# A change to a kernel

A Trainium2 kernel in Tile for eight cores. Each change is traced through the code before it is run; then its result is given, and at the end why.

## The inputs

From the reference program:

~~~python
kernel_name = 'mk_prb_d1_jaxref_r4_11a978'
~~~

The reference program's inputs, by name, type and shape, before any split over the cores:

~~~text
L0_attn_x: bfloat16 [1, 4096, 256]
L0_attn_wq: bfloat16 [256, 256]
L0_attn_wk: bfloat16 [256, 256]
L0_attn_wv: bfloat16 [256, 256]
L0_attn_wgq: bfloat16 [256, 128]
L0_attn_wgk: bfloat16 [256, 128]
L0_attn_wgv: bfloat16 [256, 128]
L0_attn_r_out_w: bfloat16 [128, 256]
L0_attn_gate_local_w: bfloat16 [16, 16]
L0_attn_gate_remote_w: bfloat16 [16, 16]
L0_attn_w_out: bfloat16 [256, 256]
L0_ffn_Wr: bfloat16 [8, 256]
L0_ffn_W1: bfloat16 [8, 1024, 256]
L0_ffn_W2: bfloat16 [8, 256, 1024]
L0_ffn_W3: bfloat16 [8, 1024, 256]
~~~

## The kernel

This version passes the check below.

~~~python
from contextlib import ExitStack
import numpy as np
import ml_dtypes
import concourse.bass as bass
from concourse import mybir
from concourse.libnrt import PhysicalAddress
from concourse.replica_groups import get_dma_mask_from_physical, logical_to_physical_core_id
G = [list(range(8))]
BF = mybir.dt.bfloat16
F32 = mybir.dt.float32
F16 = mybir.dt.float16
AF = mybir.ActivationFunctionType
OP = mybir.AluOpType
AX = mybir.AxisListType
C = 112
NE = 7
def input_shard_spec():
    s = ("core_a", "core_b", "hbm")
    return {
        "L0_ffn_W1": (None, s, None),
        "L0_ffn_W3": (None, s, None),
        "L0_ffn_W2": (None, s, None),
    }
def _consts():
    bf = ml_dtypes.bfloat16
    p = np.arange(128)[:, None]
    f = np.arange(128)[None, :]
    ident = (p == f).astype(np.float32)
    tri = (p <= f).astype(np.float32)
    ones = np.ones((128, 128), np.float32)
    poolm = np.zeros((128, 2), np.float32)
    poolm[:64, 0] = 1 / 64
    poolm[64:, 1] = 1 / 64
    i = np.arange(64)[None, :]
    band = ((p > i) & (p <= i + 64)).astype(np.float32)
    band2 = np.concatenate([band, band], 1)
    cb = np.concatenate([ident, tri, ones, band2, poolm], 1).astype(bf)
    tab = np.zeros((8, 128, 128 + 512), np.float32)
    t = np.arange(512)[None, :]
    for r in range(8):
        b0 = band2.copy()
        if r == 0:
            b0[:64] = 0
        tab[r, :, :128] = b0
        tab[r, :, 128:] = (p % 64) <= (r * 8 + t // 64)
    cf = np.zeros((128, 46), np.float32)
    cf[:, 0] = 0.25 * ((np.arange(128) % 32) < 16)
    cf[:, 1] = 0.25 * ((np.arange(128) % 32) >= 16)
    cf[:, 2:2 + NE] = np.arange(128)[:, None] + C * np.arange(NE)[None, :]
    cf[:, 9:37] = np.tile(7 - np.arange(7), 4)[None, :]
    cf[:, 37] = -0.5
    cf[:, 38:46] = (np.arange(128)[:, None] // 16) == np.arange(8)[None, :]
    return cb, tab.astype(bf), cf
def kernel(tc, ins, outs):
    nc = tc.nc
    out = outs[0]
    V, A, P_, T = nc.vector, nc.scalar, nc.gpsimd, nc.tensor
    x = ins["L0_attn_x"][0]
    cb, tab, cf = _consts()
    cb_d = nc.inline_tensor(cb, name="cb_d")
    tab_d = nc.inline_tensor(tab, name="tab_d")
    cf_d = nc.inline_tensor(cf, name="cf_d")
    pid = nc.sync.partition_id()
    with tc.sbuf_pool(name="sb", bufs=1) as sb, tc.sbuf_pool(name="wk", bufs=2) as wk, \
            tc.psum_pool(name="ps", bufs=6) as pp, tc.psum_pool(name="pa", bufs=1) as pa:
        def ps(shape=(128, 512), dt=F32):
            return pp.tile(list(shape), dt, name="psb", tag="ps")
        cbt = sb.tile([128, cb.shape[1]], BF, name="cbt")
        nc.scalar.dma_start(out=cbt[:], in_=cb_d[:, :])
        ident, tri, ones, band, poolm = cbt[:, 0:128], cbt[:, 128:256], cbt[:, 256:384], cbt[:, 384:512], cbt[:, 512:514]
        w13 = sb.tile([128, 2, 8, 256], BF, name="w13", tag="sA")
        w2 = sb.tile([128, 2, 1024], BF, name="w2", tag="sB")
        W1d, W3d = ins["L0_ffn_W1"], ins["L0_ffn_W3"]
        W2d = ins["L0_ffn_W2"][:, :, :].rearrange("e d f -> (e d) f").rearrange("(g p) f -> p g f", p=128)
        xb = sb.tile([128, 4, 256], BF, name="xb")
        xh = sb.tile([64, 256], BF, name="xh")
        wts = {}
        def wload(eng, nm):
            d = ins["L0_attn_" + nm]
            t = sb.tile([128, 2, d.shape[1]], BF, name="t_" + nm)
            eng.dma_start(out=t[:], in_=d[:, :].rearrange("(k p) n -> p k n", p=128))
            wts[nm] = t
        nc.scalar.dma_start(out=w13[:, 0, 0], in_=W1d[0])
        nc.scalar.dma_start(out=w13[:, 1, 0], in_=W3d[0])
        nc.scalar.dma_start(out=w2[:, 0], in_=W2d[:, 0])
        nc.sync.dma_start(out=xb[:], in_=x[bass.ds(pid * 512, 512), :].rearrange("(j p) d -> p j d", p=128))
        nc.sync.dma_start(out=xh[:], in_=x[bass.ds((pid * 512 + 4032) % 4096, 64), :])
        cft = sb.tile([128, cf.shape[1]], F32, name="cft")
        nc.gpsimd.dma_start(out=cft[:], in_=cf_d[:, :])
        wr = sb.tile([8, 256], BF, name="wr")
        nc.gpsimd.dma_start(out=wr[:], in_=ins["L0_ffn_Wr"][:, :])
        wload(nc.gpsimd, "wq")
        wload(nc.sync, "wk")
        nc.sync.dma_start(out=w13[:, 0, 1:4], in_=W1d[1:4].rearrange("e f d -> f e d"))
        nc.sync.dma_start(out=w13[:, 1, 1:4], in_=W3d[1:4].rearrange("e f d -> f e d"))
        wload(nc.sync, "wv")
        tabt = sb.tile([128, 640], BF, name="tabt")
        nc.sync.dma_start(out=tabt[:], in_=tab_d[bass.ds(pid, 1), :, :].rearrange("o p f -> p (o f)"))
        lmask = tabt[:, 128:640]
        gw = sb.tile([128, 2, 2], BF, name="gw")
        with nc.allow_non_contiguous_dma(reason="tiny gate columns"):
            for i, nm in enumerate(("gate_local_w", "gate_remote_w")):
                nc.sync.dma_start(out=gw[:, i, :], in_=ins["L0_attn_" + nm][:, :].rearrange("(k h) d -> (h d) k", k=2))
        for k in range(2):
            nc.sync.dma_start(out=w13[:, k, 4:8], in_=(W1d, W3d)[k][4:8].rearrange("e f d -> f e d"))
        nc.sync.dma_start(out=w2[:, 1], in_=W2d[:, 1])
        for nm in ("wgq", "wgk", "wgv", "w_out"):
            wload(nc.sync, nm)
        rout = sb.tile([128, 256], BF, name="rout")
        nc.sync.dma_start(out=rout[:], in_=ins["L0_attn_r_out_w"][:, :])
        st = sb.tile([128, 5, 6], F32, name="st")
        mv = sb.tile([128, 5, 2], F32, name="mv")
        rs = sb.tile([128, 5], F32, name="rs")
        nh = sb.tile([128, 5], F32, name="nh")
        P_.memset(nh[:], -0.5)
        P_.memset(mv[:], 1.0)
        P_.tensor_tensor(rs[:], mv[:, :, 1], nh[:], OP.pow)
        mine = [sb.tile([128, 768], BF, name=f"mine{e}") for e in range(8)]
        wall = [sb.tile([128, 8, 768], BF, name=f"wall{e}") for e in range(8)]
        pl_mine = sb.tile([128, 2, 8], BF, name="pl_mine")
        pl_all = sb.tile([128, 8, 16], BF, name="pl_all")
        es = ExitStack()
        cc = es.enter_context(tc.collective(replica_groups=G, shared_outs=[pl_all[:]] + [w[:] for w in wall], sems=9))
        def w13T(e, evac):
            t = ps((128, 512), BF)
            for b in range(2):
                T.transpose(t[:, b * 128:(b + 1) * 128], w13[:, 0, e, b * 128:(b + 1) * 128], ident)
                T.transpose(t[:, 256 + b * 128:384 + b * 128], w13[:, 1, e, b * 128:(b + 1) * 128], ident)
            evac(mine[e][:, 0:512], t[:])
        def w2T(g, evac):
            t = ps((128, 8, 4, 32), BF)
            for f in range(8):
                T.transpose(t[:, f].rearrange("p e d -> p (e d)"), w2[:, g, f * 128:(f + 1) * 128], ident)
            for i in range(4):
                evac(mine[g * 4 + i][:, 512:768].rearrange("p (f d) -> p f d", d=32), t[:, :, i, :])
        def send(e):
            cc.remote_dma_broadcast_einops(wall[e][:], mine[e][:], remote_sem=cc.sems[e], repeat="R p f -> S p R f")
        def w2v(e, f):
            return wall[e][:, :, 512 + f * 32:544 + f * 32]
        io16 = sb.tile([128, C * NE], F16, name="io16")
        P_.iota(io16[:], [[1, C * NE]], base=0, channel_multiplier=0, allow_small_or_imprecise_dtypes=True)
        io16 = io16[:]
        idon = sb.tile([128, 256], F16, name="idon")
        P_.tensor_copy(idon[:, 0:128], ident)
        P_.memset(idon[:, 128:256], 1.0)
        id16, on16 = idon[:, 0:128], idon[:, 128:256]
        Vx = sb.tile([128, 8, 16, 17], BF, name="Vx")
        P_.memset(Vx[:, :, :, 16:17], 1.0)
        GVx = sb.tile([128, 4, 2, 17], BF, name="GVx")
        P_.memset(GVx[:], 0.0)
        P_.memset(GVx[0:64, :, 0, 16:17], 1.0)
        P_.memset(GVx[64:128, :, 1, 16:17], 1.0)
        mfull = sb.tile([128, 2, 4, 128], BF, name="mfull")
        P_.tensor_copy(mfull[:, 0, 1:4, :], band.unsqueeze(1).to_broadcast([128, 3, 128]))
        P_.tensor_copy(mfull[:, 1, :, :], band.unsqueeze(1).to_broadcast([128, 4, 128]))
        w13T(0, A.copy)
        V.bn_stats(st[:, 0, :], xb[:, 0, :])
        V.bn_stats(st[:, 1, :], xb[:, 1, :])
        w2T(0, A.copy)
        send(0)
        for j in range(4):
            if j >= 2:
                V.bn_stats(st[:, j, :], xb[:, j, :])
            V.bn_aggr(mv[:, j, :], st[:, j, :])
        V.bn_stats(st[0:64, 4, :], xh[:])
        V.bn_aggr(mv[0:64, 4, :], st[0:64, 4, :])
        V.tensor_scalar(rs[:], mv[:, :, 1], 1e-5, None, OP.add)
        P_.tensor_tensor(rs[:], rs[:], nh[:], OP.pow)
        xT = sb.tile([128, 2, 512], BF, name="xT", tag="sX")
        for k in range(2):
            t = ps(dt=BF)
            for j in range(4):
                T.transpose(t[:, j * 128:(j + 1) * 128], xb[:, j, k * 128:(k + 1) * 128], ident)
            A.copy(xT[:, k, :], t[:])
        wrT = sb.tile([128, 2, 8], BF, name="wrT")
        t = ps((128, 16), BF)
        for k in range(2):
            T.transpose(t[:, k * 8:(k + 1) * 8], wr[:, k * 128:(k + 1) * 128], ident[0:8, 0:8])
        A.copy(wrT[:].rearrange("p k e -> p (k e)"), t[:])
        w13T(1, A.copy)
        send(1)
        lg = ps((128, 64))
        for k in range(2):
            T.matmul(lg[:, 32:40], ones, wrT[:, k, :], start=(k == 0), stop=(k == 1))
        for j in range(4):
            for k in range(2):
                T.matmul(lg[:, j * 8:(j + 1) * 8], xT[:, k, j * 128:(j + 1) * 128], wrT[:, k, :], start=(k == 0), stop=(k == 1))
        swr = sb.tile([128, 8], F32, name="swr")
        V.tensor_copy(swr[:], lg[:, 32:40])
        l = sb.tile([128, 4, 8], F32, name="l")
        mb = mv[:, 0:4, 0:1].to_broadcast([128, 4, 8])
        V.tensor_tensor(l[:], mb, swr[:].unsqueeze(1).to_broadcast([128, 4, 8]), OP.mult)
        V.tensor_tensor(l[:], lg[:, 0:32].rearrange("p (j e) -> p j e", j=4), l[:], OP.subtract)
        P_.tensor_copy(mfull[:, 0, 0, :], tabt[:, 0:128])
        xn = sb.tile([128, 4, 256], BF, name="xn")
        xnh = sb.tile([64, 256], BF, name="xnh")
        for j in range(4):
            V.tensor_scalar(xn[:, j, :], xb[:, j, :], mv[:, j, 0:1], rs[:, j:j + 1], OP.subtract, OP.mult)
        V.tensor_scalar(xnh[:], xh[:], mv[0:64, 4, 0:1], rs[0:64, 4:5], OP.subtract, OP.mult)
        V.tensor_tensor(l[:], l[:], rs[:, 0:4].unsqueeze(2).to_broadcast([128, 4, 8]), OP.mult)
        xnT = sb.tile([128, 2, 576], BF, name="xnT")
        own = xnT[:, :, 64:576]
        for k in range(2):
            t = ps(dt=BF)
            for j in range(4):
                T.transpose(t[:, j * 128:(j + 1) * 128], xn[:, j, k * 128:(k + 1) * 128], ident)
            V.tensor_copy(xnT[:, k, 64:576], t[:])
        t = ps((128, 128), BF)
        for k in range(2):
            T.transpose(t[:, k * 64:(k + 1) * 64], xnh[:, k * 128:(k + 1) * 128], ident[0:64, 0:64])
        A.copy(xnT[:, :, 0:64], t[:].rearrange("p (k t) -> p k t", k=2))
        t = ps((128, 16))
        for k in range(2):
            for j in range(4):
                T.matmul(t[:, k * 8 + 2 * j:k * 8 + 2 * j + 2], xn[:, j, k * 128:(k + 1) * 128], poolm, start=True, stop=True)
        A.copy(pl_mine[:].rearrange("p k c -> p (k c)"), t[:])
        cc.remote_dma_broadcast_einops(pl_all[:], pl_mine[:].rearrange("p k c -> p (k c)"), remote_sem=cc.sems[8], repeat="R p f -> S p R f")
        mx = sb.tile([128, 4], F32, name="mx")
        m2 = sb.tile([128, 4], F32, name="m2")
        w_ = sb.tile([128, 4, 7], F32, name="w_")
        oh = sb.tile([128, 4, 7], BF, name="oh")
        rev = cft[:, 9:37].rearrange("p (j e) -> p j e", j=4)
        V.tensor_reduce(mx[:], l[:, :, 1:8], AX.X, OP.max)
        V.tensor_tensor(w_[:], l[:, :, 1:8], mx[:].unsqueeze(2).to_broadcast([128, 4, 7]), OP.is_equal)
        V.tensor_tensor(w_[:], w_[:], rev, OP.mult)
        V.tensor_reduce(m2[:], w_[:], AX.X, OP.max)
        V.tensor_tensor(oh[:], rev, m2[:].unsqueeze(2).to_broadcast([128, 4, 7]), OP.is_equal)
        pos = sb.tile([128, 4], F32, name="pos")
        kb = sb.tile([128, 4], F32, name="kb")
        key = sb.tile([128, 4], F32, name="key")
        V.tensor_scalar(kb[:], m2[:], -float(C), float(7 * C - 1), OP.mult, OP.add)
        gx = sb.tile([128, 4, 8], F32, name="gx")
        pz = sb.tile([128, 4], F32, name="pz")
        pt = sb.tile([128, 4], F32, name="pt")
        g0 = sb.tile([128, 4], F32, name="g0")
        ge = sb.tile([128, 4], F32, name="ge")
        ma = sb.tile([128, 4], F32, name="ma")
        V.tensor_tensor(ma[:], mx[:], l[:, :, 0], OP.max)
        P_.tensor_tensor(gx[:], l[:], ma[:].unsqueeze(2).to_broadcast([128, 4, 8]), OP.subtract)
        P_.tensor_tensor(pt[:], mx[:], ma[:], OP.subtract)
        Qeo = sb.tile([128, 2, 2, 512], BF, name="Qeo")
        KT = sb.tile([128, 2, 576], BF, name="KT", tag="sK")
        def qk(hh):
            t = ps()
            for k in range(2):
                T.matmul(t[:], wts["wq"][:, k, hh * 128:(hh + 1) * 128], own[:, k, :], start=(k == 0), stop=(k == 1))
            for eo in range(2):
                A.activation(Qeo[:, hh, eo, :], t[:], AF.Identity, scale=cft[:, eo:eo + 1])
            for lo, hi in ((0, 320), (320, 576)):
                t = ps((128, hi - lo))
                for k in range(2):
                    T.matmul(t[:], wts["wk"][:, k, hh * 128:(hh + 1) * 128], xnT[:, k, lo:hi], start=(k == 0), stop=(k == 1))
                V.tensor_copy(KT[:, hh, lo:hi], t[:])
        def vproj(n2):
            t = ps()
            for i in range(2):
                n = n2 * 2 + i
                for k in range(2):
                    T.matmul(t[:, i * 256:(i + 1) * 256], xnT[:, k, 64 * n:64 * n + 128], wts["wv"][:, k, :], start=(k == 0), stop=(k == 1))
            V.tensor_copy(Vx[:, 2 * n2:2 * n2 + 2, :, 0:16], t[:].rearrange("p (n h d) -> p n h d", n=2, h=16))
        def scores(bh, hh):
            sc = [ps() for _ in range(4)]
            for i in range(4):
                n = bh * 4 + i
                for r in range(4):
                    T.matmul(sc[r][:, i * 128:(i + 1) * 128].rearrange("p (e q) -> p e q", e=2), KT[32 * r:32 * r + 32, hh, 64 * n:64 * n + 128],
                             Qeo[32 * r:32 * r + 32, hh, :, 64 * n:64 * n + 64], start=True, stop=True)
            pes = []
            for r in range(4):
                pe = wk.tile([128, 4, 2, 64], BF, name="pe", tag="pe", bufs=8)
                A.activation(pe[:].rearrange("p n e q -> p (n e q)"), sc[r][:], AF.Exp)
                (P_ if r == 1 else V).tensor_tensor(pe[:].rearrange("p n e q -> p n (e q)"), pe[:].rearrange("p n e q -> p n (e q)"), mfull[:, bh], OP.mult)
                pes.append(pe)
            return pes
        def pvmm(bh, hh, pes, pv):
            for r in range(4):
                for i in range(4):
                    n = bh * 4 + i
                    for eo in range(2):
                        h = hh * 8 + r * 2 + eo
                        T.matmul(pv[64 * (n % 2):64 * (n % 2) + 64, i // 2, h * 17:h * 17 + 17], pes[r][:, i, eo, :], Vx[:, n, h, :],
                                 start=True, stop=True)
        att = sb.tile([128, 4, 256], BF, name="att")
        lall = sb.tile([128, 100], F32, name="lall")
        lsum = lall[:, 0:64].rearrange("p (j h) -> p j h", j=4)
        gts = sb.tile([128, 4, 2, 16], F32, name="gts")
        def pvfin(bh, pv):
            pvv = pv[:, :, 0:272].rearrange("p j (h d) -> p j h d", d=17)
            ls = lsum[:, 2 * bh:2 * bh + 2, :]
            V.tensor_copy(ls, pvv[:, :, :, 16])
            rl = wk.tile([128, 2, 16], F32, name="rl")
            V.reciprocal(rl[:], ls)
            V.tensor_tensor(rl[:], rl[:], gts[:, 2 * bh:2 * bh + 2, 0, :], OP.mult)
            for jj in range(2):
                V.tensor_tensor(att[:, 2 * bh + jj, :].rearrange("p (h d) -> p h d", d=16), pvv[:, jj, :, 0:16],
                                rl[:, jj, :].unsqueeze(2).to_broadcast([128, 16, 16]), OP.mult)
        h0 = sb.tile([128, 8, 512], BF, name="h0")
        def e0up(f):
            a, b = ps(), ps()
            for k in range(2):
                T.matmul(a[:], wall[0][:, f, k * 128:(k + 1) * 128], own[:, k, :], start=(k == 0), stop=(k == 1))
            for k in range(2):
                T.matmul(b[:], wall[0][:, f, 256 + k * 128:384 + k * 128], own[:, k, :], start=(k == 0), stop=(k == 1))
            th = sb.tile([128, 512], F32, name=f"th{f}", tag="sX" if f % 2 else "sY")
            ab = wk.tile([128, 512], BF, name="ab", tag="sa", bufs=3)
            A.activation(th[:], a[:], AF.Tanh, scale=0.5)
            A.copy(ab[:], b[:])
            V.scalar_tensor_tensor(th[:], th[:], 1.0, a[:], OP.add, OP.mult)
            P_.tensor_tensor(h0[:, f, :], th[:], ab[:], OP.mult)
        def pcnt():
            pc = ps((128, 32))
            T.matmul(pc[:, 0:28], tri, oh[:].rearrange("p j e -> p (j e)"), start=True, stop=False, skip_group_check=True)
            for i in range(3):
                n = 3 - i
                T.matmul(pc[:, 7 * (i + 1):28].rearrange("p (j e) -> p j e", e=7), ones, oh[:, i:i + 1, :].to_broadcast([128, n, 7]),
                         start=False, stop=(i == 2), skip_group_check=True)
            A.activation(gx[:], gx[:], AF.Exp)
            A.activation(pt[:], pt[:], AF.Exp)
            V.tensor_tensor(w_[:], pc[:, 0:28].rearrange("p (j e) -> p j e", j=4), oh[:], OP.mult)
            V.tensor_reduce(pos[:], w_[:], AX.X, OP.add)
            V.tensor_scalar(key[:], pos[:], float(C), 1200.0, OP.is_gt, OP.mult)
            V.tensor_tensor(key[:], key[:], pos[:], OP.add)
            V.tensor_tensor(key[:], key[:], kb[:], OP.add)
        G2 = sb.tile([128, 2, 2, 8], BF, name="G2")
        for hh in range(2):
            for i in range(2):
                P_.tensor_tensor(G2[:, hh, i, :], cft[:, 38:46], gw[:, i, hh:hh + 1].to_broadcast([128, 8]), OP.mult)
        def gates():
            t = ps((128, 4, 2, 16))
            for j in range(4):
                for hh in range(2):
                    for eo in range(2):
                        T.matmul(t[:, j, :, hh * 8:hh * 8 + 8], Qeo[:, hh, eo, j * 128:(j + 1) * 128], G2[:, hh, :, :],
                                 start=(eo == 0), stop=(eo == 1))
            A.activation(gts[:], t[:], AF.Tanh, scale=2.0)
            P_.tensor_scalar(gts[:], gts[:], 0.5, 0.5, OP.mult, OP.add)
        def topgate1():
            V.tensor_reduce(pz[:], gx[:], AX.X, OP.add)
            V.reciprocal(pz[:], pz[:])
            P_.tensor_tensor(g0[:], gx[:, :, 0], pz[:], OP.mult)
            P_.tensor_tensor(ge[:], pt[:], pz[:], OP.mult)
            P_.tensor_tensor(pz[:], g0[:], ge[:], OP.add)
            P_.tensor_scalar(pz[:], pz[:], 1e-9, None, OP.max)
        def topgate2():
            V.reciprocal(pz[:], pz[:])
            P_.tensor_tensor(g0[:], g0[:], pz[:], OP.mult)
            P_.tensor_scalar(g0[:], g0[:], 0.5, None, OP.mult)
            P_.tensor_tensor(ge[:], ge[:], pz[:], OP.mult)
        GQ = sb.tile([128, 2, 512], BF, name="GQ")
        def gq():
            t = ps()
            for k in range(2):
                T.matmul(t[:], wts["wgq"][:, k, :], own[:, k, :], start=(k == 0), stop=(k == 1))
            for eo in range(2):
                A.activation(GQ[:, eo, :], t[:], AF.Identity, scale=cft[:, eo:eo + 1])
        plc = sb.tile([128, 2, 64], BF, name="plc")
        def getpl():
            cc.wait_inc(cc.sems[8], 16, acquire=[pl_all[:]])
            P_.tensor_copy(plc[:].rearrange("p k (r c) -> p k r c", c=8), pl_all[:].rearrange("p r (k c) -> p k r c", c=8))
        S = sb.tile([128, 4, C * NE], BF, name="S")
        dg = sb.tile([128, 4, 128], F16, name="dg")
        def dispatch(j):
            V.tensor_scalar(S[:, j, :], io16, key[:, j:j + 1], None, OP.is_equal)
            V.tensor_scalar(dg[:, j, :], id16, key[:, j:j + 1], None, OP.mult)
        GKT = sb.tile([128, 64], BF, name="GKT")
        def latkv():
            t = ps((128, 256))
            for k in range(2):
                T.matmul(t[:, 0:64], wts["wgk"][:, k, :], plc[:, k, :], start=(k == 0), stop=(k == 1))
            for eo in range(2):
                for k in range(2):
                    T.matmul(t[64 * eo:64 * eo + 64, 128:256], plc[:, k, :], wts["wgv"][:, k, :], start=(k == 0), stop=(k == 1))
            V.tensor_copy(GKT[:], t[:, 0:64])
            for eo in range(2):
                V.tensor_copy(GVx[64 * eo:64 * eo + 64, :, eo, 0:16],
                              t[64 * eo:64 * eo + 64, 128:256].rearrange("p (r e d) -> p r e d", e=2, d=16)[:, :, eo, :])
        def latscores():
            sc = [ps() for _ in range(4)]
            for r in range(4):
                for eo in range(2):
                    T.matmul(sc[r][64 * eo:64 * eo + 64, :], GKT[32 * r:32 * r + 32, :], GQ[32 * r:32 * r + 32, eo, :], start=True, stop=True)
            pls = []
            for r in range(4):
                pe = sb.tile([128, 512], BF, name=f"pel{r}")
                A.activation(pe[:], sc[r][:], AF.Exp)
                (P_ if r == 1 else V).tensor_tensor(pe[:], pe[:], lmask, OP.mult)
                pls.append(pe)
            return pls
        xg = sb.tile([128, 2, C * NE], BF, name="xg", tag="sC")
        HC = C * NE // 2
        def gather(k, hf, evac):
            t = ps((128, HC))
            for j in range(4):
                T.matmul(t[:], xn[:, j, k * 128:(k + 1) * 128], S[:, j, hf * HC:(hf + 1) * HC], start=(j == 0), stop=(j == 3))
            evac(xg[:, k, hf * HC:(hf + 1) * HC], t[:])
        rem = sb.tile([128, 4, 128], BF, name="rem")
        rlsum = lall[:, 64:96].rearrange("p (j h) -> p j h", j=4)
        def latpv(pls):
            for jp in range(2):
                t = ps((128, 272))
                for jj in range(2):
                    j = jp * 2 + jj
                    for r in range(4):
                        T.matmul(t[:, jj * 136 + r * 34:jj * 136 + (r + 1) * 34], pls[r][:, j * 128:(j + 1) * 128],
                                 GVx[:, r, :, :].rearrange("p e d -> p (e d)"), start=True, stop=True)
                tv = t[:].rearrange("p (j h d) -> p j h d", j=2, d=17)
                ls = rlsum[:, 2 * jp:2 * jp + 2, :]
                V.tensor_copy(ls, tv[:, :, :, 16])
                rl = wk.tile([128, 2, 8], F32, name="rl2")
                V.reciprocal(rl[:], ls)
                for jj in range(2):
                    V.tensor_tensor(rem[:, 2 * jp + jj, :].rearrange("p (h d) -> p h d", d=16), tv[:, jj, :, 0:16],
                                    rl[:, jj, :].unsqueeze(2).to_broadcast([128, 8, 16]), OP.mult)
        remT = sb.tile([128, 512], BF, name="remT")
        attT = sb.tile([128, 2, 512], BF, name="attT")
        def tail_attn(step):
            if step == 0:
                t = ps(dt=BF)
                for j in range(4):
                    T.transpose(t[:, j * 128:(j + 1) * 128], rem[:, j, :], ident)
                V.tensor_copy(remT[:], t[:])
            elif step == 1:
                for jp in range(2):
                    t = ps()
                    for jj in range(2):
                        j = jp * 2 + jj
                        T.matmul(t[:, jj * 256:(jj + 1) * 256], remT[:, j * 128:(j + 1) * 128], rout[:], start=True, stop=True)
                    rg = wk.tile([128, 2, 16, 16], BF, name="rg")
                    for jj in range(2):
                        V.tensor_tensor(rg[:, jj], t[:, jj * 256:(jj + 1) * 256].rearrange("p (h d) -> p h d", d=16),
                                        gts[:, 2 * jp + jj, 1, :].unsqueeze(2).to_broadcast([128, 16, 16]), OP.mult)
                    V.tensor_tensor(att[:, 2 * jp:2 * jp + 2, :], att[:, 2 * jp:2 * jp + 2, :], rg[:].rearrange("p j h d -> p j (h d)"), OP.add)
            elif step == 2:
                for k in range(2):
                    t = ps(dt=BF)
                    for j in range(4):
                        T.transpose(t[:, j * 128:(j + 1) * 128], att[:, j, k * 128:(k + 1) * 128], ident)
                    V.tensor_copy(attT[:, k, :], t[:])
            elif step == 3:
                for jp in range(2):
                    t = ps()
                    for jj in range(2):
                        j = jp * 2 + jj
                        for k in range(2):
                            T.matmul(t[:, jj * 256:(jj + 1) * 256], attT[:, k, j * 128:(j + 1) * 128], wts["w_out"][:, k, :], start=(k == 0), stop=(k == 1))
                    V.tensor_tensor(base[:, 2 * jp:2 * jp + 2, :], t[:].rearrange("p (j d) -> p j d", j=2), xb[:, 2 * jp:2 * jp + 2, :], OP.add)
        qk(0)
        w13T(2, A.copy)
        send(2)
        p00 = scores(0, 0)
        vproj(0)
        w13T(3, V.tensor_copy)
        send(3)
        qk(1)
        vproj(1)
        pcnt()
        p01 = scores(0, 1)
        vproj(2)
        w2T(1, V.tensor_copy)
        w13T(4, V.tensor_copy)
        send(4)
        vproj(3)
        cc.wait_inc(cc.sems[0], 16, acquire=[wall[0][:]])
        pv = pa.tile([128, 2, 512], F32, name="pv", tag="acc")
        e0up(0)
        pvmm(0, 0, p00, pv)
        gates()
        w13T(5, A.copy)
        send(5)
        p10 = scores(1, 0)
        topgate1()
        e0up(1)
        pvmm(0, 1, p01, pv)
        pvfin(0, pv)
        w13T(6, A.copy)
        send(6)
        w13T(7, V.tensor_copy)
        send(7)
        e0up(2)
        p11 = scores(1, 1)
        topgate2()
        getpl()
        gq()
        latkv()
        e0up(3)
        pv = pa.tile([128, 2, 512], F32, name="pv", tag="acc")
        pvmm(1, 0, p10, pv)
        pls = latscores()
        for j in range(4):
            dispatch(j)
        e0up(4)
        pvmm(1, 1, p11, pv)
        pvfin(1, pv)
        latpv(pls)
        e0up(5)
        base = sb.tile([128, 4, 256], F32, name="base", tag="sB")
        tail_attn(0)
        gather(0, 0, A.copy)
        gather(1, 0, A.copy)
        e0up(6)
        tail_attn(1)
        gather(0, 1, A.copy)
        gather(1, 1, A.copy)
        e0up(7)
        tail_attn(2)
        krow = sb.tile([C, 512], F16, name="krow")
        ST = sb.tile([C, NE, 512], BF, name="ST", tag="sA")
        def mkrow():
            t = ps((C, 512))
            for j in range(4):
                T.matmul(t[:, j * 128:(j + 1) * 128], on16[:, 0:C], dg[:, j, :], start=True, stop=True)
            A.copy(krow[:], t[:])
        mkrow()
        tail_attn(3)
        def e0down():
            for jp in range(2):
                t = ps()
                for jj in range(2):
                    j = jp * 2 + jj
                    for f in range(8):
                        T.matmul(t[:, jj * 256:(jj + 1) * 256], h0[:, f, j * 128:(j + 1) * 128], w2v(0, f), start=(f == 0), stop=(f == 7))
                for jj in range(2):
                    j = jp * 2 + jj
                    V.scalar_tensor_tensor(base[:, j, :], t[:, jj * 256:(jj + 1) * 256], g0[:, j:j + 1], base[:, j, :], OP.mult, OP.add)
        e0down()
        for e in range(1, 8):
            cc.wait_inc(cc.sems[e], 16, acquire=[wall[e][:]])
        acc = pa.tile([128, 4, 256], F32, name="acc", tag="acc")
        hs = {}
        def up(e):
            W = wall[e + 1]
            h = wk.tile([128, 8, C], BF, name="h", tag="h", bufs=2)
            for q in range(2):
                a, b = ps((128, 4 * C)), ps((128, 4 * C))
                for i in range(4):
                    f = q * 4 + i
                    for dst, o in ((a, 0), (b, 256)):
                        for k in range(2):
                            T.matmul(dst[:, i * C:(i + 1) * C], W[:, f, o + k * 128:o + (k + 1) * 128], xg[:, k, e * C:(e + 1) * C], start=(k == 0), stop=(k == 1))
                sa = wk.tile([128, 4 * C], BF, name="sa2", tag="sa", bufs=3)
                A.activation(sa[:], a[:], AF.Silu)
                V.tensor_tensor(h[:, q * 4:(q + 1) * 4, :].rearrange("p f c -> p (f c)"), b[:], sa[:], OP.mult)
            V.tensor_scalar(ST[:, e, :], krow[:], cft[0:C, 2 + e:3 + e], None, OP.is_equal)
            hs[e] = h
        ys = {}
        def down(e):
            y = ps((C, 256))
            for f in range(8):
                T.matmul(y[:], hs[e][:, f, :], w2v(e + 1, f), start=(f == 0), stop=(f == 7))
            ysb = wk.tile([C, 256], BF, name="ysb", tag="ysb", bufs=2)
            A.copy(ysb[:], y[:])
            ys[e] = ysb
        def comb(e, first=True):
            for j in range(4):
                T.matmul(acc[:, j, :], ST[:, e, j * 128:(j + 1) * 128], ys[e][:], start=(first and e == 0 and j % 2 == 0), stop=(e == NE - 1), skip_group_check=True)
        def small(shape, dt=F32):
            return wk.tile(list(shape), dt, name="sm_", tag="sm_", bufs=2)
        def wtile(shape, dt):
            return wk.tile(list(shape), dt, name="pe_s", tag="pe", bufs=8)
        def softmax_rows(sc, bias, w):
            ss, pp_ = [], []
            for r in range(4):
                s_ = wtile((128, 2, w), F32)
                V.tensor_tensor(s_[:], sc[r][:], bias[:].unsqueeze(1).to_broadcast([128, 2, w]), OP.add)
                ss.append(s_)
            for r in range(4):
                m_ = small((128, 2))
                V.tensor_reduce(m_[:], ss[r][:], AX.X, OP.max)
                V.tensor_tensor(ss[r][:], ss[r][:], m_[:].unsqueeze(2).to_broadcast([128, 2, w]), OP.subtract)
                p_ = wtile((128, 2, w), BF)
                A.activation(p_[:], ss[r][:], AF.Exp)
                pp_.append(p_)
            return pp_
        def maskbias(m_ap, w):
            t = ps((128, w), BF)
            T.transpose(t[:], m_ap, ident[0:w, 0:w])
            b_ = wk.tile([128, w], F32, name="bias_s", tag="sa", bufs=3)
            V.tensor_scalar(b_[:], t[:], 1.0, 1e30, OP.subtract, OP.mult)
            return b_
        def slow_local():
            for j in range(4):
                mt = wtile((128, 128), BF)
                for w in range(2):
                    V.tensor_copy(mt[:, 64 * w:64 * w + 64], mfull[:, j // 2, (j % 2) * 2 + w, 0:64])
                bias = maskbias(mt[:], 128)
                for hh in range(2):
                    sc = [ps((128, 2, 128)) for _ in range(4)]
                    for r in range(4):
                        for eo in range(2):
                            for w in range(2):
                                n = 2 * j + w
                                T.matmul(sc[r][64 * w:64 * w + 64, eo, :], Qeo[32 * r:32 * r + 32, hh, eo, 64 * n:64 * n + 64],
                                         KT[32 * r:32 * r + 32, hh, 64 * n:64 * n + 128], start=True, stop=True)
                    pr = softmax_rows(sc, bias, 128)
                    for r in range(4):
                        pts = []
                        for eo in range(2):
                            tp = ps((128, 128), BF)
                            T.transpose(tp[:], pr[r][:, eo, :], ident)
                            pT = wtile((128, 128), BF)
                            V.tensor_copy(pT[:], tp[:])
                            pts.append(pT)
                        pv_ = ps((128, 2, 17))
                        for eo in range(2):
                            h = hh * 8 + 2 * r + eo
                            for w in range(2):
                                T.matmul(pv_[64 * w:64 * w + 64, eo, :], pts[eo][:, 64 * w:64 * w + 64], Vx[:, 2 * j + w, h, :], start=True, stop=True)
                        h = hh * 8 + 2 * r
                        rl_ = small((128, 2))
                        V.tensor_copy(rl_[:], pv_[:, :, 16])
                        V.reciprocal(rl_[:], rl_[:])
                        V.tensor_tensor(rl_[:], rl_[:], gts[:, j, 0, h:h + 2], OP.mult)
                        V.tensor_tensor(att[:, j, h * 16:h * 16 + 32].rearrange("p (h d) -> p h d", d=16), pv_[:, :, 0:16],
                                        rl_[:].unsqueeze(2).to_broadcast([128, 2, 16]), OP.mult)
        def slow_latent():
            for j in range(4):
                bias = maskbias(lmask[0:64, j * 128:(j + 1) * 128], 64)
                sc = [ps((128, 2, 64)) for _ in range(4)]
                for r in range(4):
                    for eo in range(2):
                        T.matmul(sc[r][:, eo, :], GQ[32 * r:32 * r + 32, eo, j * 128:(j + 1) * 128], GKT[32 * r:32 * r + 32, :], start=True, stop=True)
                pr = softmax_rows(sc, bias, 64)
                for r in range(4):
                    tp = ps((128, 128), BF)
                    T.transpose(tp[:], pr[r][:].rearrange("p e n -> p (e n)"), ident)
                    pT = wtile((128, 128), BF)
                    V.tensor_copy(pT[:], tp[:])
                    pv_ = ps((128, 2, 17))
                    T.matmul(pv_[:].rearrange("p e d -> p (e d)"), pT[:], GVx[:, r, :, :].rearrange("p e d -> p (e d)"), start=True, stop=True)
                    rl_ = small((128, 2))
                    V.tensor_copy(rl_[:], pv_[:, :, 16])
                    V.reciprocal(rl_[:], rl_[:])
                    V.tensor_tensor(rem[:, j, r * 32:r * 32 + 32].rearrange("p (h d) -> p h d", d=16), pv_[:, :, 0:16],
                                    rl_[:].unsqueeze(2).to_broadcast([128, 2, 16]), OP.mult)
        def extra_round():
            k2 = small((128, 4))
            V.tensor_scalar(pos[:], pos[:], float(-C), None, OP.add)
            V.tensor_scalar(key[:], pos[:], float(C), 1200.0, OP.is_gt, OP.mult)
            V.tensor_scalar(k2[:], pos[:], 0.5, 2000.0, OP.is_lt, OP.mult)
            V.tensor_tensor(key[:], key[:], k2[:], OP.add)
            V.tensor_tensor(key[:], key[:], pos[:], OP.add)
            V.tensor_tensor(key[:], key[:], kb[:], OP.add)
            for j in range(4):
                dispatch(j)
            for hf in range(2):
                for k in range(2):
                    gather(k, hf, A.copy)
            mkrow()
            for e in range(NE):
                up(e)
                down(e)
                comb(e, first=False)
        flag = sb.tile([1, 1], mybir.dt.int32, name="flag")
        V.tensor_scalar(lall[:, 96:100], pos[:], float(C), None, OP.is_le)
        fl = sb.tile([128, 100], F32, name="fl")
        okc = sb.tile([128, 1], BF, name="okc")
        V.tensor_scalar(fl[:], lall[:], 1e-30, None, OP.is_ge)
        V.scalar_tensor_tensor(fl[:], lall[:], 1e30, fl[:], OP.is_le, OP.mult)
        V.tensor_reduce(okc[:], fl[:], AX.X, OP.min)
        t = ps((1, 1))
        T.matmul(t[:], okc[:], ones[:, 0:1], start=True, stop=True)
        V.tensor_copy(flag[:], t[:])
        up(0)
        for e in range(NE):
            if e + 1 < NE:
                up(e + 1)
            down(e)
            if e:
                comb(e - 1)
        comb(NE - 1)
        es.close()
        okv = nc.values_load(flag[0:1, 0:1], min_val=0, max_val=128)
        with tc.If(okv < 128, preferred_fallthrough_block=False):
            slow_local()
            slow_latent()
            for step in range(4):
                tail_attn(step)
            e0down()
            with tc.For_i(1, 5):
                extra_round()
        ob = [sb.tile([128, 256], BF, name=f"ob{j}", tag=("sK", "sX", "sY", "sC")[j]) for j in range(4)]
        fin = [wall[1 + j // 3][:, :, (j % 3) * 256:(j % 3) * 256 + 256] for j in range(4)]
        for j in range(4):
            V.scalar_tensor_tensor(ob[j][:], acc[:, j, :], ge[:, j:j + 1], base[:, j, :], OP.mult, OP.add)
        ov = out[0].rearrange("(r j p) d -> p r j d", r=8, p=128)
        with tc.collective(replica_groups=G, shared_outs=fin, sems=4) as cc:
            for arm in tc.SwitchCoreId([mybir.EngineType.Pool, mybir.EngineType.SP]):
                r = arm.logical % 8
                node = arm.pa.node_id % 2
                def phys(q):
                    return logical_to_physical_core_id(arm.logical - r + q, node)
                to = PhysicalAddress.from_phys(phys(0))
                masks = [get_dma_mask_from_physical(phys(q), phys(0)) for q in range(8)]
                for j in range(4):
                    cc.remote_dma(fin[j][:, r, :], ob[j][:], remote_sem=cc.sems[j], dma_engine_mask=masks[r],
                                  pid=to.pnc, routing_id=to.rid)
                if r == 0:
                    total = sum(bin(m).count("1") for m in masks)
                    for j in range(4):
                        cc.wait_inc(cc.sems[j], total, acquire=[fin[j]])
                        nc.sync.dma_start(out=ov[:, :, j, :], in_=fin[j])
~~~

## The check

Each version is built for the chip and then run in the instruction-level simulator with its race detector on. The run must end, and the outputs must be finite and agree with the reference within bounds. A version can fail by a data race, a semaphore race, a deadlock, NaN or inf, wrong values, a read of memory that it has not written, or a refusal by the build. The simulator fills memory that was never written with NaN and refuses most reads of bytes that still belong to an earlier tile. Tile gives a tile its slot at its first write; tiles of one tag take their slots in the order in which the code first writes them, while other ready work may be reordered; a deadlock over slots is found when the kernel is built.

## Change 1, to the kernel above

~~~diff
--- before.py
+++ after.py
@@ -670,7 +670,12 @@
         comb(NE - 1)
         es.close()
         okv = nc.values_load(flag[0:1, 0:1], min_val=0, max_val=128)
-        with tc.If(okv < 128, preferred_fallthrough_block=False):
+        obp = [sb.tile([128, 2, 256], BF, name=f"ob{i}", tag=("sX", "sY")[i]) for i in range(2)]
+        ob = [obp[j // 2][:, j % 2, :] for j in range(4)]
+        def finish_out():
+            for j in range(4):
+                V.scalar_tensor_tensor(ob[j], acc[:, j, :], ge[:, j:j + 1], base[:, j, :], OP.mult, OP.add)
+        with tc.If(okv < 128, preferred_fallthrough_block=False) as cmp:
             slow_local()
             slow_latent()
             for step in range(4):
@@ -678,10 +683,10 @@
             e0down()
             with tc.For_i(1, 5):
                 extra_round()
-        ob = [sb.tile([128, 256], BF, name=f"ob{j}", tag=("sK", "sX", "sY", "sC")[j]) for j in range(4)]
+            finish_out()
+        with cmp.Else():
+            finish_out()
         fin = [wall[1 + j // 3][:, :, (j % 3) * 256:(j % 3) * 256 + 256] for j in range(4)]
-        for j in range(4):
-            V.scalar_tensor_tensor(ob[j][:], acc[:, j, :], ge[:, j:j + 1], base[:, j, :], OP.mult, OP.add)
         ov = out[0].rearrange("(r j p) d -> p r j d", r=8, p=128)
         with tc.collective(replica_groups=G, shared_outs=fin, sems=4) as cc:
             for arm in tc.SwitchCoreId([mybir.EngineType.Pool, mybir.EngineType.SP]):
@@ -692,7 +697,7 @@
                 to = PhysicalAddress.from_phys(phys(0))
                 masks = [get_dma_mask_from_physical(phys(q), phys(0)) for q in range(8)]
                 for j in range(4):
-                    cc.remote_dma(fin[j][:, r, :], ob[j][:], remote_sem=cc.sems[j], dma_engine_mask=masks[r],
+                    cc.remote_dma(fin[j][:, r, :], ob[j], remote_sem=cc.sems[j], dma_engine_mask=masks[r],
                                   pid=to.pnc, routing_id=to.rid)
                 if r == 0:
                     total = sum(bin(m).count("1") for m in masks)
~~~

### Trace

1. Hunks in order.
- Hunk 1 makes `obp`, two tiles `[128, 2, 256]` bf16 with tags `sX` and `sY`. `ob[j]` becomes the AP `obp[j // 2][:, j % 2, :]`. `finish_out` holds the four V instructions that read PSUM `acc`, `ge` and `base`. The `If` gains `as cmp`.
- Hunk 2 removes the four `ob` tiles with tags `sK`, `sX`, `sY`, `sC` and the V loop after the `If`. It calls `finish_out()` at the end of the `If` body, after the `For_i`, and once more in `with cmp.Else():`.
- Hunk 3 passes `ob[j]` instead of `ob[j][:]` to `cc.remote_dma`.

2. Shapes and indices. For j = 0, `ob[0] = obp[0][:, 0, :]`; j = 1 gives `obp[0][:, 1, :]`; j = 2 gives `obp[1][:, 0, :]`; j = 3 gives `obp[1][:, 1, :]`. Each is 128 partitions by 256 bf16. The four regions are disjoint, 512 bytes each, two per tile. Indexing a tile gives an AP, so `ob[j]` without `[:]` is of the kind that `ob[j][:]` was. `acc[:, j, :]` and `base[:, j, :]` are `[128, 256]` and `ge[:, j:j + 1]` is `[128, 1]`. All agree.

3. Space. `obp` needs 1024 bytes per partition. Slot `sX` is sized by `xT` (2·512·2 = 2048) and `th1`, `th3`, `th5`, `th7` (512·4 = 2048). Slot `sY` is sized by `th0` to `th6`, also 2048. `sK` keeps `KT` at 2304 and `sC` keeps `xg` at 3136. Nothing grows.

4. Could the slots still be held when `obp` is first written, so that the build finds a cycle? Order in `sX`: `xT`, `th1`, `th3`, `th5`, `th7`, `obp[0]`. Order in `sY`: `th0`, `th2`, `th4`, `th6`, `obp[1]`. The last accessor of each `th` is `P_.tensor_tensor(h0[:, f, :], th[:], ab[:], OP.mult)` in `e0up`, and `e0up(7)` stands well before the `If`. Inside the `If` neither `slow_local`, `slow_latent`, `tail_attn`, `e0down` nor `extra_round` names a `th` or `xT`. `e0down` reads `h0`, which has its own tag. So both slots can be released before the `If` is entered, and no release lies inside the body that wants the slot. No cycle.

5. What would the old tags have done? `KT` is read in `slow_local`, and `xg` is rewritten and read in `extra_round`. Both accesses are inside the `If` body, so a tile of `sK` or `sC` first written in a branch would have met a release inside that body. The change drops both tags, so that danger is absent.

6. Does the first write inside a branch leave the other branch writing foreign bytes? The slot is given at the first write, in the `If` body's `finish_out`. The `Else` writes the same tile objects, hence the same addresses. The physical owner before is `th7` for `sX` and `th6` for `sY`, both last read by Pool. On the `Else` path, V before the branch ran `e0down`: `V.scalar_tensor_tensor(base[:, j, :], t[...]...)` needs matmuls over all f of `h0`, and those need Pool's multiplies. V's in-order stream therefore puts every Pool read of `th` before the new write, whatever waits the branch carries. How the builder books a tile first written in one arm and used after both is not in the printed lines; no printed rule forbids it.

7. Are all bytes written on both paths before the remote send? The `If` arm runs four writes j = 0..3; the `Else` arm runs the same four. Exactly one arm executes, so each `ob[j]` is fully written. `with cmp.Else():` directly follows the `If`, as required, since `finish_out` is the last statement of the body and no statement lies between.

8. `acc` on the `Else` path. `comb` writes `acc` with `stop=(e == NE - 1)`; the final `comb(NE - 1)` is traced before the `If`. V reads `acc` in `finish_out`, a RAW dependence from TensorE to VectorE across the branch entry. Tile tracks it by access history and emits the wait. TensorE has no instruction in the `Else` arm and nothing afterwards touches the two banks of `acc`, 4·256·4 = 4096 bytes. No bank collision there.

9. `acc` on the `If` path. `For_i(1, 5)` runs `extra_round` four times; each ends in `comb(e, first=False)` for e = 0..6. `finish_out` is written after the loop, outside its `with`, so it runs once on the finished sum. Had it been indented into the loop, `base` would still be only read, but that is not the case. `tail_attn(3)` rebuilds `base` and `e0down` adds expert 0 before it, so `base` is right too. `ge` is not changed by `extra_round`.

10. Operand legality. `V.scalar_tensor_tensor` has one PSUM tensor input (`acc`), one SBUF tensor (`base`), an SBUF pointer scalar and an SBUF bf16 output. The Trainium skill, on PSUM, allows a VectorE instruction at most one tensor input from PSUM; that holds. All operands start at partition 0, so the quadrant hang of the vector-engine page needs two SBUF tensor inputs in different quadrants and does not arise. Four such instructions in a row write disjoint bytes and read nothing of each other.

11. `ge` is written by Pool in `topgate2`, before the branch, and read by V in both arms. The same kind of tracked dependence as `acc` covers it. `base` is written by V itself in `e0down`; that read-after-write is also tracked and far apart, with the whole of the expert loop between.

12. The remote send. `cc.remote_dma(fin[j][:, r, :], ob[j], ...)` reads 512 contiguous bytes per partition with a row pitch of the tile; the source byte count is unchanged, and the masks are unchanged; because the masks are, the semaphore total `sum(bin(m).count("1") for m in masks)` is unchanged. The two sends from one tile read disjoint halves, and reads do not conflict.

13. Does `fin` now overlap a live reader? `fin` lies in `wall[1]` and `wall[2]`, read by `up` and `down`, also in `extra_round`. The collective still opens after both arms, with the same `shared_outs=fin`, so its readiness is still traced after those reads. `finish_out` reads no `wall`. Unchanged.

14. Names. `cmp` is new and collides with nothing used later. `finish_out` closes over `ob`, `acc`, `ge`, `base`, all bound before the call. The rebinding of `cc` comes later and no function called in the arms uses it.

15. Weighing. No fault follows from the printed lines. The riskiest new access is the first write of `obp` in a branch, into slots that `th7` and `th6` held; the Pool multiply in `e0up(7)` with the `e0down` chain before the `If` closes it. What remains is how the builder treats a tile that is born in one arm and read after both, on which the Trainium skill does not say. The forecast is that the version passes.

Verdict before the run: it passes the check (chance of passing: 77 in 100).

### Result

The version passed the check.

## Why change 1 passed

A near version deadlocked:

~~~text
concourse.bass_interp.DeadlockException: Deadlock detected!
Tile ob0_1493 (needed by I-3374, InstTensorScalarPtr from kernel.py::676) is waiting for a slot of tag 'sK' of pool 'sb' (bufs=1); all of that tag's slots are held by KT_324.
If the tiles on a line above must be live at the same time, raise bufs= for their tag or give some of them another tag.
Core 0, ins I-3375, InstTensorScalarPtr from kernel.py::676 deadlocked waiting for instruction I-3374, InstTensorScalarPtr from kernel.py::676 to start in instruction I-3375
[cut]
~~~

From that version to this one:

~~~diff
--- before.py
+++ after.py
@@ -671,8 +671,9 @@
         es.close()
         okv = nc.values_load(flag[0:1, 0:1], min_val=0, max_val=128)
-        ob = [sb.tile([128, 256], BF, name=f"ob{j}", tag=("sK", "sX", "sY", "sC")[j]) for j in range(4)]
+        obp = [sb.tile([128, 2, 256], BF, name=f"ob{i}", tag=("sX", "sY")[i]) for i in range(2)]
+        ob = [obp[j // 2][:, j % 2, :] for j in range(4)]
         def finish_out():
             for j in range(4):
-                V.scalar_tensor_tensor(ob[j][:], acc[:, j, :], ge[:, j:j + 1], base[:, j, :], OP.mult, OP.add)
+                V.scalar_tensor_tensor(ob[j], acc[:, j, :], ge[:, j:j + 1], base[:, j, :], OP.mult, OP.add)
         with tc.If(okv < 128, preferred_fallthrough_block=False) as cmp:
             slow_local()
@@ -697,5 +698,5 @@
                 masks = [get_dma_mask_from_physical(phys(q), phys(0)) for q in range(8)]
                 for j in range(4):
-                    cc.remote_dma(fin[j][:, r, :], ob[j][:], remote_sem=cc.sems[j], dma_engine_mask=masks[r],
+                    cc.remote_dma(fin[j][:, r, :], ob[j], remote_sem=cc.sems[j], dma_engine_mask=masks[r],
                                   pid=to.pnc, routing_id=to.rid)
                 if r == 0:
~~~

The case could most easily have broken at the output tiles' slots, because `finish_out()` now makes their first write inside an arm. The pool `sb` has `bufs=1`, so that write waits until the slot's earlier tile is released.

The line that holds is `tag=("sX", "sY")[i]`. The last tiles there are `th7` and `th6`. Their last reader is `P_.tensor_tensor(h0[:, f, :], th[:], ab[:], OP.mult)` in `e0up`, before the `If`, and nothing in either arm names them.

The near version kept `tag=("sK", "sX", "sY", "sC")[j]`. Its message says `ob0_1493` waits for a slot of tag 'sK' held by `KT_324`. `slow_local()` reads `KT` in the arm where `finish_out()` writes `ob[0]`.

The deciding rule comes from the message (a slot still held blocks the first write) and from the code. Likely `KT`'s release falls due only after the whole `If`, which is scheduled as one unit, while the write sits inside it. `sC` has the same shape, since `extra_round` uses `xg`; that stop was not run.

In the kernel before the change, the same tags were safe because the writes followed the `If`. The near version deadlocked over slots, so it gave no program for a chip.

The trace in hindsight. Steps 4 and 5 decided it: the `th` tiles end before the `If`, while `KT` and `xg` are used inside it, and step 5 predicted the near version's hold on `sK` before it was shown. Its wording that the release lies inside the body is not shown by the message: the reads of `KT` stand before `finish_out()` in that body, so a release right after them would not have blocked the write. Recounted: `xT` 2·512·2 = 2048 bytes, `th` 512·4 = 2048, `KT` 2·576·2 = 2304, `xg` 2·784·2 = 3136, `obp` 1024, all as in step 3; `acc` is 4·256·4 = 4096 bytes, as in step 8. Steps 6 and 15 left open how the builder treats a tile first written in one arm and read after both; the pass settles that for this build. Whether the simulated run took the `If` arm is not shown.

To carry over. When the first write of a tile moves into an `If` arm and its tag has `bufs=1`, check that the slot's earlier tile, if it was first written before the `If`, also has its last access before the `If`, and not inside it.
